# A change to a kernel

A Trainium2 kernel in raw Bass. Each change is traced through the code before it is run; then its result is given, and at the end why.

## The inputs

The reference program's inputs, by name, type and shape:

~~~text
r_last_memory: float32 [512, 512]
r_all_memory: float32 [512, 200, 512]
r_mask: int32 [512, 50]
L0_rec_item_matrix_transpose: float32 [1024, 12500]
L0_rec_We: float32 [512, 512]
L0_rec_Ue: float32 [512, 512]
L0_rec_Ve: float32 [1, 512]
~~~

## The kernel

This version passes the check below.

~~~python
from contextlib import ExitStack
import numpy as np
import concourse.bass as bass
from concourse import mybir
ALU = mybir.AluOpType
ACT = mybir.ActivationFunctionType
AX_X = mybir.AxisListType.X
F32 = mybir.dt.float32
F32R = mybir.dt.float32r
BF16 = mybir.dt.bfloat16
I32 = mybir.dt.int32
U32 = mybir.dt.uint32
P = 128
MASKED = -1000000000.0
STEP_ROWS = 2
SLOTS = 4
CHUNK = 500
PIECE = 2
GROUP = 5
STORE_EVERY = 3
def wait(eng, sem, count):
    if not isinstance(count, int) or count > 0:
        eng.wait_ge(sem, count)
def attention_rank(nc, x_l, last_l, we_l, ue_l, ve_l, items_l, hist, out):
    STEPS, _, KT, COLS = x_l.shape
    S = COLS // STEP_ROWS
    B = last_l.shape[2]
    H = KT * P
    BODIES = STEPS // SLOTS
    BODY_ROWS = SLOTS * STEP_ROWS
    CHUNKS, PIECES = items_l.shape[0:2]
    ITEMS = CHUNKS * CHUNK
    HIST = hist.shape[1]
    ROW_TILES = B // P
    HALVES = 2
    RT = ROW_TILES // HALVES
    HALF = RT * P
    GROUPS = CHUNKS // GROUP
    CT = PIECES * PIECE
    COLUMNS = ROW_TILES * HIST
    SCATTER_BODIES = COLUMNS // SLOTS
    ZERO_PARTS = 2
    ZERO_BODIES = ROW_TILES * ZERO_PARTS // SLOTS
    SCATTER_FROM = ZERO_BODIES + 3
    assert B == STEPS * STEP_ROWS == BODIES * BODY_ROWS and CHUNKS == GROUPS * GROUP
    assert CT == 2 * KT and SLOTS == KT and SCATTER_BODIES * SLOTS == COLUMNS and SCATTER_FROM + SCATTER_BODIES < BODIES
    mask_bias = nc.dram_tensor("mask_bias", (B * ITEMS, 1), BF16, kind="Internal").ap()
    mask_rows = mask_bias.rearrange("(b i) o -> b (i o)", b=B)
    with ExitStack() as ctx:
        def sb(name, shape, dt):
            return ctx.enter_context(nc.sbuf_tensor(name, shape, dt))
        def sem(name):
            return ctx.enter_context(nc.semaphore(name))
        def shared(name, shape, dt):
            start = -(-nc.sbuf_base // 32) * 32
            tensor = sb(name, shape, dt)
            taken = [start]
            def under(name, shape, dt):
                at = taken[0]
                taken[0] = at + 4 * int(np.prod(shape[1:]))
                assert taken[0] <= start + 4 * int(np.prod(tensor.shape[1:]))
                return nc.alloc_sbuf_tensor_at(name, shape, dt, offset=at)
            return tensor, under
        we_at = -(-nc.sbuf_base // 32) * 32
        probs, under_probs = shared("probs", [P, RT, ITEMS], F32)
        th = [under_probs(f"th{s}", [P, KT, COLS], F32) for s in range(2)]
        we_raw = nc.alloc_sbuf_tensor_at("we_raw", [P, KT, H], F32, offset=we_at)
        x = [under_probs(f"x{s}", [P, KT, COLS], F32) for s in range(SLOTS)]
        x_hi = [under_probs(f"x_hi{s}", [P, KT, COLS], F32R) for s in range(2)]
        x_lo = [under_probs(f"x_lo{s}", [P, KT, COLS], F32R) for s in range(2)]
        ue_hi = under_probs("ue_hi", [P, KT, H], F32R)
        ue_lo = under_probs("ue_lo", [P, KT, H], F32R)
        q_t = under_probs("q_t", [P, KT, B], F32)
        weighted = under_probs("weighted", [P, 2, COLS], F32)
        weighted_hi = under_probs("weighted_hi", [P, 2, COLS], F32R)
        weighted_lo = under_probs("weighted_lo", [P, 2, COLS], F32R)
        cat_hi = sb("cat_hi", [P, CT, B], F32R)
        cat_lo = sb("cat_lo", [P, CT, B], F32R)
        item = sb("item", [P, PIECES, PIECE, CHUNK], F32)
        item_hi, under_item_hi = shared("item_hi", [P, PIECES, PIECE, CHUNK], F32R)
        item_lo, under_item_lo = shared("item_lo", [P, PIECES, PIECE, CHUNK], F32R)
        last = under_item_hi("last", [P, KT, B], F32)
        ue_raw = under_item_lo("ue_raw", [P, KT, H], F32)
        masks = sb("masks", [P, RT, CHUNK], BF16)
        raw_logits = sb("raw_logits", [P, RT, CHUNK], F32)
        attn = sb("attn", [P, 2, COLS], F32)
        ones_f = sb("ones_f", [P, P], F32)
        ones = sb("ones", [P, P], F32R)
        ve = sb("ve", [P, KT], F32)
        q_now = sb("q_now", [P, KT, BODY_ROWS], F32)
        ctx_now = sb("ctx_now", [P, KT, BODY_ROWS], F32)
        denom_now = sb("denom_now", [P, BODY_ROWS], F32)
        denom_rec = sb("denom_rec", [P, BODY_ROWS], F32)
        ctx_norm = sb("ctx_norm", [P, KT, BODY_ROWS], F32)
        ctx_hi = sb("ctx_hi", [P, KT, BODY_ROWS], F32R)
        neg_max = sb("neg_max", [P, 2, STEP_ROWS], F32)
        hist_i = under_item_lo("hist_i", [P, ROW_TILES, HIST], I32)
        hist_f = under_item_lo("hist_f", [P, ROW_TILES, HIST], F32)
        hist_t = under_item_lo("hist_t", [P, ROW_TILES, HIST], F32)
        row_base = under_item_lo("row_base", [P, ROW_TILES, HIST], F32)
        where = sb("where", [P, COLUMNS], U32)
        where_now = sb("where_now", [P, SLOTS], U32)
        where_body = sb("where_body", [P, SLOTS], U32)
        zero = sb("zero", [P, 1], U32)
        masked_const = sb("masked_const", [P, 1], BF16)
        chunk_neg_max = sb("chunk_neg_max", [P, HALVES, RT, CHUNKS], F32)
        chunk_sum = sb("chunk_sum", [P, HALVES, RT, CHUNKS], F32)
        chunk_factor = sb("chunk_factor", [P, HALVES, RT, CHUNKS], F32)
        chunk_scale = sb("chunk_scale", [P, HALVES, RT, CHUNKS], F32)
        row_neg_max = sb("row_neg_max", [P, HALVES, RT], F32)
        row_sum = sb("row_sum", [P, HALVES, RT], F32)
        row_rec = sb("row_rec", [P, HALVES, RT], F32)
        junk = sb("junk", [P, HALVES, RT, CHUNKS], F32)
        k_ps = ctx.enter_context(nc.psum_tensor("k_ps", [P, KT, 512], F32))
        score_ps = ctx.enter_context(nc.psum_tensor("score_ps", [P, 2, 512], F32))
        logit_ps = ctx.enter_context(nc.psum_tensor("logit_ps", [P, RT, 512], F32))
        we_loaded = [sem(f"we_loaded{k}") for k in range(KT)]
        ue_loaded = sem("ue_loaded")
        ve_loaded = sem("ve_loaded")
        last_loaded = [sem(f"last_loaded{k}") for k in range(KT)]
        hist_loaded = sem("hist_loaded")
        x_loaded = [sem(f"x_loaded{s}") for s in range(SLOTS)]
        ones_set = sem("ones_set")
        zeros_set = sem("zeros_set")
        mask_zeroed = sem("mask_zeroed")
        where_step = sem("where_step")
        where_copied = sem("where_copied")
        scattered = sem("scattered")
        mask_complete = sem("mask_complete")
        q_made = sem("q_made")
        q_copied = sem("q_copied")
        q_staged = sem("q_staged")
        ue_hi_made = sem("ue_hi_made")
        ue_lo_made = sem("ue_lo_made")
        x_hi_made = sem("x_hi_made")
        x_lo_made = sem("x_lo_made")
        keys_made = sem("keys_made")
        tanh_made = sem("tanh_made")
        weighted_made = sem("weighted_made")
        weighted_hi_made = sem("weighted_hi_made")
        weighted_lo_made = sem("weighted_lo_made")
        scores_made = sem("scores_made")
        neg_max_made = sem("neg_max_made")
        attn_made = sem("attn_made")
        ctx_made = sem("ctx_made")
        denom_rec_made = sem("denom_rec_made")
        ctx_normalised = sem("ctx_normalised")
        ctx_hi_made = sem("ctx_hi_made")
        ctx_split = sem("ctx_split")
        cat_hi_made = sem("cat_hi_made")
        cat_lo_made = sem("cat_lo_made")
        item_loaded = [sem(f"item_loaded{p}") for p in range(PIECES)]
        item_hi_made = [sem(f"item_hi_made{p}") for p in range(PIECES)]
        item_lo_made = [sem(f"item_lo_made{p}") for p in range(PIECES)]
        mask_loaded = [sem(f"mask_loaded{r}") for r in range(RT)]
        logits_made = [sem(f"logits_made{r}") for r in range(RT)]
        item_used = [sem(f"item_used{p}") for p in range(PIECES - 1)] + [logits_made[RT - 1]]
        logits_out = [sem(f"logits_out{r}") for r in range(RT)]
        neg_made = [sem(f"neg_made{r}") for r in range(RT)]
        exp_made = [sem(f"exp_made{r}") for r in range(RT)]
        row_max_made = sem("row_max_made")
        factor_made = sem("factor_made")
        sum_made = sem("sum_made")
        rec_made = sem("rec_made")
        scale_made = sem("scale_made")
        scaled_pool = sem("scaled_pool")
        scaled_dve = sem("scaled_dve")
        scaled_act = sem("scaled_act")
        stored_a = sem("stored_a")
        stored_sp = sem("stored_sp")
        stored_act = sem("stored_act")
        out_halves = out.rearrange("(h r p) i -> h p r i", h=HALVES, r=RT)
        def rows_of(half, rt):
            return slice((half * RT + rt) * P, (half * RT + rt + 1) * P)
        block = ctx.enter_context(nc.Block())
        @block.sync
        def _(sp):
            for k in range(KT):
                sp.dma_start(last[:, k], last_l[:, k]).then_inc(last_loaded[k], 16)
            sp.dma_start(x[0][:], x_l[0]).then_inc(x_loaded[0], 16)
            sp.dma_start(x[1][:], x_l[1]).then_inc(x_loaded[1], 16)
            sp.dma_start(hist_i[:], hist.rearrange("(r p) j -> p r j", p=P)).then_inc(hist_loaded, 16)
            for s in range(2, SLOTS):
                sp.dma_start(x[s][:], x_l[s]).then_inc(x_loaded[s], 16)
            def load_x(i, u):
                sp.wait_ge(ctx_made, (i * SLOTS + (u + 1 - SLOTS)) * STEP_ROWS)
                sp.dma_start(x[u][:], x_l[i * SLOTS + u]).then_inc(x_loaded[u], 16)
            sp.wait_ge(zeros_set, 1)
            zeros = item[:].rearrange("p a b c -> p (a b c)").bitcast(BF16)
            width = ITEMS // ZERO_PARTS
            for n in range(ROW_TILES * ZERO_PARTS):
                load_x(1 + n // SLOTS, n % SLOTS)
                r, c = divmod(n, ZERO_PARTS)
                sp.dma_start(mask_rows[r * P:(r + 1) * P, c * width:(c + 1) * width],
                             zeros[:, 0:width]).then_inc(mask_zeroed, 16)
            with sp.Fori(1 + ZERO_BODIES, BODIES) as i:
                for u in range(SLOTS):
                    load_x(i, u)
            sp.wait_ge(mask_zeroed, 16 * ZERO_PARTS * ROW_TILES)
            for pc in range(PIECES):
                sp.dma_start(item[:, pc], items_l[0, pc]).then_inc(item_loaded[pc], 16)
            for half in range(HALVES):
                with sp.Fori(1 if half == 0 else 0, CHUNKS) as c:
                    for pc in range(PIECES):
                        sp.wait_ge(item_hi_made[pc], c + half * CHUNKS)
                        sp.wait_ge(item_lo_made[pc], c + half * CHUNKS)
                        sp.dma_start(item[:, pc], items_l[c, pc]).then_inc(item_loaded[pc], 16)
            for g in range(GROUPS):
                sp.wait_ge(scaled_dve, g + 2)
                cols = slice(g * GROUP * CHUNK, (g + 1) * GROUP * CHUNK)
                sp.dma_start(out[rows_of(HALVES - 1, 0), cols], probs[:, 0, cols]).then_inc(stored_sp, 16)
            sp.wait_ge(stored_sp, 16 * GROUPS)
        @block.gpsimd
        def _(pool):
            nc.gpsimd.memset(item[:], 0.0).then_inc(zeros_set, 1)
            nc.gpsimd.memset(ones_f[:], 1.0).then_inc(ones_set, 1)
            nc.gpsimd.memset(ctx_norm[:], 0.0).then_inc(ctx_split, 1)
            nc.gpsimd.memset(masked_const[:], MASKED).then_inc(where_step, 1)
            nc.gpsimd.memset(zero[:], 0).then_inc(where_step, 1)
            for r in range(ROW_TILES):
                nc.gpsimd.iota(row_base[:, r], pattern=[[0, HIST]], base=r * P * ITEMS,
                               channel_multiplier=ITEMS,
                               allow_small_or_imprecise_dtypes=True).then_inc(where_step, 1)
            done = [2 + ROW_TILES]
            def link(instruction):
                instruction.then_inc(where_step, 1)
                done[0] += 1
                pool.wait_ge(where_step, done[0])
            outside = float(B * ITEMS + 1)
            pool.wait_ge(hist_loaded, 16)
            link(nc.gpsimd.tensor_scalar(hist_t[:], hist_i[:], 0.0, float(ITEMS), ALU.is_lt, ALU.mult))
            link(nc.gpsimd.tensor_copy(hist_f[:], hist_i[:]))
            link(nc.gpsimd.tensor_tensor(hist_f[:], hist_f[:], hist_t[:], ALU.add))
            link(nc.gpsimd.tensor_scalar(hist_t[:], hist_f[:], 0.0, None, ALU.is_ge))
            link(nc.gpsimd.tensor_tensor(row_base[:], row_base[:], hist_f[:], ALU.add))
            link(nc.gpsimd.tensor_scalar(hist_f[:], hist_f[:], float(ITEMS), None, ALU.is_lt))
            link(nc.gpsimd.tensor_tensor(hist_t[:], hist_t[:], hist_f[:], ALU.mult))
            link(nc.gpsimd.tensor_scalar(row_base[:], row_base[:], -outside, None, ALU.add))
            link(nc.gpsimd.tensor_tensor(row_base[:], row_base[:], hist_t[:], ALU.mult))
            link(nc.gpsimd.tensor_scalar(where[:], row_base[:].rearrange("p r j -> p (r j)"),
                                         outside, None, ALU.add))
            def stage_q(i):
                rows = slice(i * BODY_ROWS, (i + 1) * BODY_ROWS) if isinstance(i, int) \
                    else bass.ds(i * BODY_ROWS, BODY_ROWS)
                nc.gpsimd.tensor_copy(q_now[:], q_t[:, :, rows]).then_inc(q_staged, 1)
            pool.wait_ge(q_copied, KT)
            stage_q(0)
            def copies(i, last_body=False):
                if not last_body:
                    pool.wait_ge(tanh_made, (i + 1) * (SLOTS * KT))
                    stage_q(i + 1)
                rows = bass.ds(i * BODY_ROWS, BODY_ROWS)
                pool.wait_ge(ctx_hi_made, i + 1)
                nc.gpsimd.tensor_copy(cat_hi[:, KT:CT, rows], ctx_hi[:])
                nc.gpsimd.tensor_tensor(cat_lo[:, KT:CT, rows], ctx_norm[:], ctx_hi[:].bitcast(F32),
                                        ALU.subtract).then_inc(ctx_split, 1)
            last_place = nc.gpsimd.to_reg(B * ITEMS - 1)
            with pool.Fori(0, SCATTER_FROM) as i:
                copies(i)
            pool.wait_ge(mask_zeroed, 16 * ZERO_PARTS * ROW_TILES)
            with pool.Fori(0, SCATTER_BODIES) as i:
                nc.gpsimd.tensor_copy(where_body[:], where[:, bass.ds(i * SLOTS, SLOTS)]).then_inc(where_copied, 1)
                pool.wait_ge(where_copied, 1)
                for s in range(SLOTS):
                    nc.gpsimd.tensor_tensor(where_now[:, s:s + 1], where_body[:, s:s + 1], zero[:],
                                            ALU.add).then_inc(where_copied, 1)
                    pool.wait_ge(where_copied, 2 + s)
                    nc.gpsimd.indirect_dma_start(
                        out=mask_bias, out_offset=bass.IndirectOffsetOnAxis(ap=where_now[:, s:s + 1], axis=0),
                        in_=masked_const[:], in_offset=None,
                        bounds_check=last_place, oob_is_err=False).then_inc(scattered, 16)
                    pool.wait_ge(scattered, i * (16 * SLOTS) + 16 * (s + 1))
                copies(i + SCATTER_FROM)
                pool.sem_clear(where_copied)
            pool.sem_inc(mask_complete, 1)
            with pool.Fori(SCATTER_FROM + SCATTER_BODIES, BODIES - 1) as i:
                copies(i)
            copies(BODIES - 1, last_body=True)
            pool.wait_ge(scale_made, RT)
            for g in range(GROUPS):
                if g == 0:
                    pool.wait_ge(scaled_dve, 1)
                    pool.wait_ge(scaled_act, 1)
                else:
                    pool.wait_ge(item_used[0], CHUNKS + STORE_EVERY * g)
                for r in range(RT if g > 0 else 0):
                    p = probs[:, r].rearrange("p (c i) -> p c i", i=CHUNK)[:, g * GROUP:(g + 1) * GROUP]
                    scale = chunk_scale[:, 0, r, g * GROUP:(g + 1) * GROUP]
                    nc.gpsimd.tensor_tensor(p, p, scale.unsqueeze(2).to_broadcast([P, GROUP, CHUNK]),
                                            ALU.mult).then_inc(scaled_pool, 1)
                wait(pool, scaled_pool, RT * g)
                wait(pool, stored_a, 16 * g)
                cols = slice(g * GROUP * CHUNK, (g + 1) * GROUP * CHUNK)
                pool.dma_start(out_halves[0, :, :, cols], probs[:, :, cols]).then_inc(stored_a, 16)
            pool.wait_ge(stored_a, 16 * GROUPS)
        @block.scalar
        def _(act):
            for k in range(KT):
                act.dma_start(we_raw[:, k], we_l[:, k]).then_inc(we_loaded[k], 16)
            act.dma_start(ue_raw[:], ue_l).then_inc(ue_loaded, 16)
            act.dma_start(ve[:], ve_l).then_inc(ve_loaded, 16)
            act.wait_ge(ones_set, 1)
            nc.scalar.activation(ones[:], ones_f[:], ACT.Copy).then_inc(ones_set, 1)
            def split_x(i, u):
                act.wait_ge(x_loaded[u % SLOTS], (i + 1) * 16)
                wait(act, keys_made, (i * SLOTS + (u - 1)) * KT)
                for k in (slice(0, KT // 2), slice(KT // 2, KT)):
                    nc.scalar.activation(x_hi[u % 2][:, k], x[u % SLOTS][:, k], ACT.Copy).then_inc(x_hi_made, 1)
            def split_item(n, pc):
                act.wait_ge(item_loaded[pc], (n + 1) * 16)
                wait(act, item_used[pc], n)
                nc.scalar.activation(item_hi[:, pc], item[:, pc], ACT.Copy).then_inc(item_hi_made[pc], 1)
            def split_weighted(i, u):
                act.wait_ge(weighted_made, (i * SLOTS + u) * KT)
                wait(act, scores_made, i * SLOTS + (u - 2))
                nc.scalar.activation(weighted_hi[:, (u - 1) % 2], weighted[:, (u - 1) % 2],
                                     ACT.Copy).then_inc(weighted_hi_made, 1)
            def attention(i, u):
                act.wait_ge(neg_max_made, i * SLOTS + u)
                wait(act, ctx_made, (i * SLOTS + (u - 2)) * STEP_ROWS)
                if u == 1:
                    wait(act, denom_rec_made, i)
                for g in range(STEP_ROWS):
                    cols = slice(g * S, (g + 1) * S)
                    row = (u - 1) % SLOTS * STEP_ROWS + g
                    nc.scalar.activation(attn[:, (u - 1) % 2, cols], score_ps[:, (u - 1) % 2, cols], ACT.Exp,
                                         bias=neg_max[:, (u - 1) % 2, g:g + 1],
                                         accum_out=denom_now[:, row:row + 1]).then_inc(attn_made, 1)
            def tanh(i, u, m):
                act.wait_ge(keys_made, (i * SLOTS + u) * KT + (m + 1))
                wait(act, weighted_made, (i * SLOTS + (u - 2)) * KT + (m + 1))
                for g in range(STEP_ROWS):
                    cols = slice(g * S, (g + 1) * S)
                    row = u * STEP_ROWS + g
                    made = nc.scalar.activation(th[u % 2][:, m, cols], k_ps[:, m, cols], ACT.Tanh,
                                                bias=q_now[:, m, row:row + 1])
                made.then_inc(tanh_made, 1)
            def step(i, u, first=False, final=False):
                if not first:
                    split_weighted(i, u)
                if not final:
                    split_x(i + (u + 1) // SLOTS, (u + 1) % SLOTS)
                else:
                    split_item(0, 0)
                    split_item(0, 1)
                if u == 0:
                    act.wait_ge(q_staged, i + 1)
                tanh(i, u, 0)
                tanh(i, u, 1)
                if not first:
                    attention(i, u)
                for m in range(2, KT):
                    tanh(i, u, m)
            split_x(0, 0)
            act.wait_ge(ue_loaded, 16)
            for m in range(KT):
                nc.scalar.activation(ue_hi[:, m], ue_raw[:, m], ACT.Copy).then_inc(ue_hi_made, 1)
            for u in range(SLOTS):
                step(0, u, first=(u == 0))
                act.wait_ge(last_loaded[u], 16)
                nc.scalar.activation(cat_hi[:, u], last[:, u], ACT.Copy).then_inc(cat_hi_made, 1)
            with act.Fori(1, BODIES - 1) as i:
                for u in range(SLOTS):
                    step(i, u)
            for u in range(SLOTS):
                step(BODIES - 1, u, final=(u == SLOTS - 1))
            split_weighted(BODIES, 0)
            def load_mask(half, rt, c):
                act.dma_start(masks[:, rt], mask_rows[rows_of(half, rt), bass.ds(c * CHUNK, CHUNK)]) \
                   .then_inc(mask_loaded[rt], 16)
            def exponentiate(half, rt, c, next_mask=True):
                act.wait_ge(neg_made[rt], c + (half * CHUNKS + 1))
                nc.scalar.activation(probs[:, rt, bass.ds(c * CHUNK, CHUNK)], raw_logits[:, rt], ACT.Exp,
                                     bias=chunk_neg_max[:, half, rt, bass.ds(c, 1)],
                                     accum_out=chunk_sum[:, half, rt, bass.ds(c, 1)]).then_inc(exp_made[rt], 1)
                if next_mask:
                    load_mask(half, rt, c + 1)
            for pc in range(2, PIECES):
                split_item(0, pc)
            act.wait_ge(mask_complete, 1)
            for rt in range(RT):
                load_mask(0, rt, 0)
            attention(BODIES, 0)
            def chunk(half, c, last_of_half=False, last_of_all=False, stored=None):
                n = c + half * CHUNKS
                if not last_of_all:
                    for pc in range(PIECES - 1):
                        split_item(n + 1, pc)
                if stored is not None:
                    act.wait_ge(stored_a, stored)
                exponentiate(half, 0, c, not last_of_half)
                if not last_of_all:
                    split_item(n + 1, PIECES - 1)
                exponentiate(half, 1, c, not last_of_half)
            def factors(half):
                act.wait_ge(row_max_made, half + 1)
                for rt in range(RT):
                    nc.scalar.activation(chunk_factor[:, half, rt], chunk_neg_max[:, half, rt], ACT.Exp,
                                         scale=-1.0, bias=row_neg_max[:, half, rt:rt + 1]).then_inc(factor_made, 1)
            def scale_group(half, g):
                for c in range(g * GROUP, (g + 1) * GROUP):
                    p = probs[:, 1, c * CHUNK:(c + 1) * CHUNK]
                    scaled = nc.scalar.activation(p, p, ACT.Copy, scale=chunk_scale[:, half, 1, c:c + 1])
                scaled.then_inc(scaled_act, 1)
            with act.Fori(0, CHUNKS - 1) as c:
                chunk(0, c)
            chunk(0, CHUNKS - 1, last_of_half=True)
            for rt in range(RT):
                load_mask(1, rt, 0)
            factors(0)
            act.wait_ge(scale_made, RT)
            scale_group(0, 0)
            with act.Fori(0, GROUPS - 1) as g:
                for c in range(GROUP):
                    chunk(1, g * GROUP + c, stored=(g * 16 + 16 if c == 0 else None))
            for c in range(CHUNKS - GROUP, CHUNKS):
                chunk(1, c, last_of_half=(c == CHUNKS - 1), last_of_all=(c == CHUNKS - 1),
                      stored=(GROUPS * 16 if c == CHUNKS - GROUP else None))
            factors(1)
            act.wait_ge(scale_made, RT * HALVES)
            for g in range(GROUPS):
                scale_group(1, g)
                act.wait_ge(scaled_act, g + 2)
                cols = slice(g * GROUP * CHUNK, (g + 1) * GROUP * CHUNK)
                act.dma_start(out[rows_of(1, 1), cols], probs[:, 1, cols]).then_inc(stored_act, 16)
            act.wait_ge(stored_act, 16 * GROUPS)
        @block.vector
        def _(dve):
            def split_x(i, u):
                for n, k in enumerate((slice(0, KT // 2), slice(KT // 2, KT))):
                    dve.wait_ge(x_hi_made, i * (SLOTS * 2) + (u * 2 + n + 1))
                    nc.vector.tensor_tensor(x_lo[u % 2][:, k], x[u % SLOTS][:, k], x_hi[u % 2][:, k].bitcast(F32),
                                            ALU.subtract).then_inc(x_lo_made, 1)
            def split_weighted(i, u):
                dve.wait_ge(weighted_hi_made, i * SLOTS + u)
                nc.vector.tensor_tensor(weighted_lo[:, (u - 1) % 2], weighted[:, (u - 1) % 2],
                                        weighted_hi[:, (u - 1) % 2].bitcast(F32),
                                        ALU.subtract).then_inc(weighted_lo_made, 1)
            def weigh(i, u, m):
                dve.wait_ge(tanh_made, (i * SLOTS + u) * KT + (m + 1))
                w = weighted[:, u % 2]
                if m == 0:
                    made = nc.vector.tensor_scalar(w, th[u % 2][:, m], ve[:, m:m + 1], None, ALU.mult)
                else:
                    dve.wait_ge(weighted_made, (i * SLOTS + u) * KT + m)
                    made = nc.vector.scalar_tensor_tensor(w, th[u % 2][:, m], ve[:, m:m + 1], w,
                                                          ALU.mult, ALU.add)
                made.then_inc(weighted_made, 1)
            def maximum(i, u):
                dve.wait_ge(scores_made, i * SLOTS + u)
                s = score_ps[:, (u - 1) % 2, 0:COLS].rearrange("p (g s) -> p g s", g=STEP_ROWS)
                wait(dve, attn_made, (i * SLOTS + (u - 2)) * STEP_ROWS)
                nc.vector.tensor_reduce(neg_max[:, (u - 1) % 2], s, AX_X, ALU.max,
                                        negate=True).then_inc(neg_max_made, 1)
            def pool_memory(i, u, g):
                dve.wait_ge(attn_made, (i * SLOTS + (u - 1)) * STEP_ROWS + (g + 1))
                cols = slice(g * S, (g + 1) * S)
                row = (u - 1) % SLOTS * STEP_ROWS + g
                for k in range(KT):
                    xs = x[(u - 1) % SLOTS][:, k, cols]
                    made = nc.vector.tensor_tensor_reduce(xs, xs, attn[:, (u - 1) % 2, cols], 1.0, 0.0, ALU.mult,
                                                          ALU.add, ctx_now[:, k, row:row + 1])
                made.then_inc(ctx_made, 1)
            def split_item(n, pc):
                dve.wait_ge(item_hi_made[pc], n + 1)
                nc.vector.tensor_tensor(item_lo[:, pc], item[:, pc], item_hi[:, pc].bitcast(F32),
                                        ALU.subtract).then_inc(item_lo_made[pc], 1)
            def normalise(i):
                nc.vector.reciprocal(denom_rec[:], denom_now[:]).then_inc(denom_rec_made, 1)
                dve.wait_ge(denom_rec_made, i)
                dve.wait_ge(ctx_made, i * (SLOTS * STEP_ROWS))
                dve.wait_ge(ctx_split, i)
                nc.vector.tensor_tensor(ctx_norm[:], ctx_now[:],
                                        denom_rec[:].unsqueeze(1).to_broadcast([P, KT, BODY_ROWS]),
                                        ALU.mult).then_inc(ctx_normalised, 1)
                dve.wait_ge(ctx_normalised, i)
                nc.vector.tensor_copy(ctx_hi[:], ctx_norm[:]).then_inc(ctx_hi_made, 1)
            def step(i, u, first=False, final=False):
                if not first:
                    split_weighted(i, u)
                if not final:
                    split_x(i + (u + 1) // SLOTS, (u + 1) % SLOTS)
                else:
                    split_item(0, 0)
                    split_item(0, 1)
                weigh(i, u, 0)
                if not first:
                    maximum(i, u)
                weigh(i, u, 1)
                if not first:
                    pool_memory(i, u, 0)
                weigh(i, u, 2)
                if not first:
                    pool_memory(i, u, 1)
                if u == 0 and not first:
                    normalise(i)
                weigh(i, u, 3)
            split_x(0, 0)
            dve.wait_ge(ue_loaded, 16)
            for m in range(KT):
                dve.wait_ge(ue_hi_made, m + 1)
                nc.vector.tensor_tensor(ue_lo[:, m], ue_raw[:, m], ue_hi[:, m].bitcast(F32),
                                        ALU.subtract).then_inc(ue_lo_made, 1)
            for m in range(KT):
                dve.wait_ge(q_made, m + 1)
                nc.vector.tensor_copy(q_t[:, m], k_ps[:, m]).then_inc(q_copied, 1)
            dve.wait_ge(ve_loaded, 16)
            for u in range(SLOTS):
                step(0, u, first=(u == 0))
                dve.wait_ge(cat_hi_made, u + 1)
                nc.vector.tensor_tensor(cat_lo[:, u], last[:, u], cat_hi[:, u].bitcast(F32),
                                        ALU.subtract).then_inc(cat_lo_made, 1)
            with dve.Fori(1, BODIES - 1) as i:
                for u in range(SLOTS):
                    step(i, u)
            for u in range(SLOTS):
                step(BODIES - 1, u, final=(u == SLOTS - 1))
            split_weighted(BODIES, 0)
            def take_logits(half, rt, c):
                n = c + half * CHUNKS
                dve.wait_ge(logits_made[rt], n + 1)
                dve.wait_ge(mask_loaded[rt], n * 16 + 16)
                wait(dve, exp_made[rt], n)
                nc.vector.tensor_tensor(raw_logits[:, rt], masks[:, rt], logit_ps[:, rt, 0:CHUNK],
                                        ALU.add).then_inc(logits_out[rt], 1)
                dve.wait_ge(logits_out[rt], n + 1)
                nc.vector.tensor_reduce(chunk_neg_max[:, half, rt, bass.ds(c, 1)], raw_logits[:, rt], AX_X,
                                        ALU.max, negate=True).then_inc(neg_made[rt], 1)
            for pc in range(2, PIECES):
                split_item(0, pc)
            maximum(BODIES, 0)
            for g in range(STEP_ROWS):
                pool_memory(BODIES, 0, g)
            normalise(BODIES)
            def chunk(half, c, last_of_all=False):
                n = c + half * CHUNKS
                if not last_of_all:
                    split_item(n + 1, 0)
                    split_item(n + 1, 1)
                take_logits(half, 0, c)
                if not last_of_all:
                    split_item(n + 1, 2)
                take_logits(half, 1, c)
                if not last_of_all:
                    split_item(n + 1, 3)
            def scales(half):
                for rt in range(RT):
                    dve.wait_ge(neg_made[rt], (half + 1) * CHUNKS)
                nc.vector.tensor_reduce(row_neg_max[:, half], chunk_neg_max[:, half], AX_X,
                                        ALU.min).then_inc(row_max_made, 1)
                dve.wait_ge(factor_made, RT * (half + 1))
                for rt in range(RT):
                    dve.wait_ge(exp_made[rt], (half + 1) * CHUNKS)
                    nc.vector.tensor_tensor_reduce(junk[:, half, rt], chunk_factor[:, half, rt],
                                                   chunk_sum[:, half, rt], 1.0, 0.0, ALU.mult, ALU.add,
                                                   row_sum[:, half, rt:rt + 1]).then_inc(sum_made, 1)
                dve.wait_ge(sum_made, RT * (half + 1))
                nc.vector.reciprocal(row_rec[:, half], row_sum[:, half]).then_inc(rec_made, 1)
                dve.wait_ge(rec_made, half + 1)
                for rt in range(RT):
                    nc.vector.tensor_scalar(chunk_scale[:, half, rt], chunk_factor[:, half, rt],
                                            row_rec[:, half, rt:rt + 1], None, ALU.mult).then_inc(scale_made, 1)
            def scale_group(half, g):
                for c in range(g * GROUP, (g + 1) * GROUP):
                    p = probs[:, 0, c * CHUNK:(c + 1) * CHUNK]
                    scaled = nc.vector.tensor_scalar(p, p, chunk_scale[:, half, 0, c:c + 1], None, ALU.mult)
                scaled.then_inc(scaled_dve, 1)
            chunk(0, 0)
            with dve.Fori(1, CHUNKS) as c:
                chunk(0, c)
            scales(0)
            dve.wait_ge(scale_made, RT)
            scale_group(0, 0)
            with dve.Fori(0, CHUNKS - 1) as c:
                chunk(1, c)
            chunk(1, CHUNKS - 1, last_of_all=True)
            scales(1)
            dve.wait_ge(scale_made, RT * HALVES)
            for g in range(GROUPS):
                scale_group(1, g)
        @block.tensor
        def _(pe):
            for k in range(KT):
                pe.wait_ge(we_loaded[k], 16)
                pe.wait_ge(last_loaded[k], 16)
                for m in range(KT):
                    made = nc.tensor.matmul(k_ps[:, m, :], we_raw[:, k, m * P:(m + 1) * P], last[:, k],
                                            start=(k == 0), stop=(k == KT - 1))
                    if k == KT - 1:
                        made.then_inc(q_made, 1)
            def keys(i, u, m):
                if isinstance(i, int) and i == 0 and u == 0:
                    pe.wait_ge(q_copied, m + 1)
                wait(pe, tanh_made, (i * SLOTS + (u - 1)) * KT + (m + 1))
                hi, lo = x_hi[u % 2], x_lo[u % 2]
                for k in range(KT):
                    w = slice(m * P, (m + 1) * P)
                    for n, (weights, moving) in enumerate(((ue_hi, hi), (ue_hi, lo), (ue_lo, hi))):
                        made = nc.tensor.matmul(k_ps[:, m, 0:COLS], weights[:, k, w], moving[:, k],
                                                start=(k == 0 and n == 0), stop=(k == KT - 1 and n == 2))
                made.then_inc(keys_made, 1)
            def scores(i, u):
                pe.wait_ge(weighted_hi_made, i * SLOTS + u)
                pe.wait_ge(weighted_lo_made, i * SLOTS + u)
                wait(pe, attn_made, (i * SLOTS + (u - 2)) * STEP_ROWS)
                b = (u - 1) % 2
                nc.tensor.matmul(score_ps[:, b, 0:COLS], ones[:], weighted_hi[:, b], start=True, stop=False)
                nc.tensor.matmul(score_ps[:, b, 0:COLS], ones[:], weighted_lo[:, b], start=False,
                                 stop=True).then_inc(scores_made, 1)
            def step(i, u, first=False):
                pe.wait_ge(x_hi_made, i * (SLOTS * 2) + (u + 1) * 2)
                pe.wait_ge(x_lo_made, i * (SLOTS * 2) + (u + 1) * 2)
                keys(i, u, 0)
                keys(i, u, 1)
                if not first:
                    scores(i, u)
                keys(i, u, 2)
                keys(i, u, 3)
            pe.wait_ge(ones_set, 2)
            pe.wait_ge(ue_hi_made, KT)
            pe.wait_ge(ue_lo_made, KT)
            for u in range(SLOTS):
                step(0, u, first=(u == 0))
            with pe.Fori(1, BODIES) as i:
                for u in range(SLOTS):
                    step(i, u)
            def products(half, c, pieces, rt, n):
                for pc in pieces:
                    for k in range(PIECE):
                        tile = pc * PIECE + k
                        w = slice((half * RT + rt) * P, (half * RT + rt + 1) * P)
                        for a, (weights, moving) in enumerate(((cat_hi, item_hi), (cat_hi, item_lo),
                                                               (cat_lo, item_hi))):
                            made = nc.tensor.matmul(logit_ps[:, rt, 0:CHUNK], weights[:, tile, w], moving[:, pc, k],
                                                    start=(tile == 0 and a == 0), stop=(tile == CT - 1 and a == 2))
                    if rt == RT - 1:
                        made.then_inc(item_used[pc], 1)
                return made
            def chunk(half, c, first=False):
                n = c + half * CHUNKS
                for part in range(2):
                    pieces = range(part * PIECES // 2, (part + 1) * PIECES // 2)
                    if first and part == 0:
                        pe.wait_ge(cat_hi_made, KT)
                        pe.wait_ge(cat_lo_made, KT)
                    if first and part == 1:
                        scores(BODIES, 0)
                        pe.wait_ge(ctx_split, BODIES // HALVES + 1)
                    for pc in pieces:
                        pe.wait_ge(item_hi_made[pc], n + 1)
                        pe.wait_ge(item_lo_made[pc], n + 1)
                    for rt in range(RT):
                        if part == 0:
                            wait(pe, logits_out[rt], n)
                        made = products(half, c, pieces, rt, n)
                        if part == 1 and rt < RT - 1:
                            made.then_inc(logits_made[rt], 1)
            chunk(0, 0, first=True)
            with pe.Fori(1, CHUNKS) as c:
                chunk(0, c)
            pe.wait_ge(ctx_split, BODIES + 1)
            with pe.Fori(0, CHUNKS) as c:
                chunk(1, c)
def kernel(r_last_memory, r_all_memory, r_mask, L0_rec_item_matrix_transpose, L0_rec_We, L0_rec_Ue, L0_rec_Ve):
    import concourse.bacc as bacc
    from concourse.bass_utils import run_bass_kernel_spmd
    B, S, H = r_all_memory.shape
    ITEMS = L0_rec_item_matrix_transpose.shape[1]
    KT = H // P
    chunks = ITEMS // CHUNK
    def features_first(w):
        return np.ascontiguousarray(np.asarray(w).reshape(-1, KT, P).transpose(2, 1, 0))
    x = np.asarray(r_all_memory).reshape(B // STEP_ROWS, STEP_ROWS * S, KT, P).transpose(0, 3, 2, 1)
    items = np.asarray(L0_rec_item_matrix_transpose).reshape(2, H, chunks, CHUNK)[::-1]
    items = items.reshape(2 * KT // PIECE, PIECE, P, chunks, CHUNK).transpose(3, 0, 2, 1, 4)
    arrays = {
        "x_l": np.ascontiguousarray(x),
        "last_l": features_first(r_last_memory),
        "we_l": features_first(L0_rec_We),
        "ue_l": features_first(L0_rec_Ue),
        "ve_l": features_first(L0_rec_Ve)[:, :, 0],
        "items_l": np.ascontiguousarray(items),
        "hist": np.ascontiguousarray(np.asarray(r_mask)),
    }
    nc = bacc.Bacc("TRN2", target_bir_lowering=False, num_devices=1)
    args = {name: nc.dram_tensor(name, a.shape, mybir.dt.from_np(a.dtype), kind="ExternalInput").ap()
            for name, a in arrays.items()}
    out = nc.dram_tensor("probs_out", (B, ITEMS), F32, kind="ExternalOutput").ap()
    attention_rank(nc, out=out, **args)
    result = run_bass_kernel_spmd(nc, [arrays], core_ids=[0])
    return result.results[0]["probs_out"]
~~~

## The check

Each version is built for the chip and then run in the instruction-level simulator with its race detector on. The run must end, and the outputs must be finite and agree with the reference within bounds. A version can fail by a data race, a semaphore race, a deadlock, NaN or inf, wrong values, a read of memory that it has not written, or a refusal by the build. The simulator fills memory that was never written with NaN and refuses most reads of bytes that still belong to an earlier tile.

## Change 1, to the kernel above

~~~diff
--- before.py
+++ after.py
@@ -136,6 +136,7 @@
         x_lo_made = sem("x_lo_made")
         keys_made = sem("keys_made")
         tanh_made = sem("tanh_made")
+        weighed_first = sem("weighed_first")
         weighted_made = sem("weighted_made")
         weighted_hi_made = sem("weighted_hi_made")
         weighted_lo_made = sem("weighted_lo_made")
@@ -311,7 +312,7 @@
                 wait(act, item_used[pc], n)
                 nc.scalar.activation(item_hi[:, pc], item[:, pc], ACT.Copy).then_inc(item_hi_made[pc], 1)
             def split_weighted(i, u):
-                act.wait_ge(weighted_made, (i * SLOTS + u) * KT)
+                act.wait_ge(weighted_made, (i * SLOTS + u) * (KT - 1))
                 wait(act, scores_made, i * SLOTS + (u - 2))
                 nc.scalar.activation(weighted_hi[:, (u - 1) % 2], weighted[:, (u - 1) % 2],
                                      ACT.Copy).then_inc(weighted_hi_made, 1)
@@ -328,13 +329,19 @@
                                          accum_out=denom_now[:, row:row + 1]).then_inc(attn_made, 1)
             def tanh(i, u, m):
                 act.wait_ge(keys_made, (i * SLOTS + u) * KT + (m + 1))
-                wait(act, weighted_made, (i * SLOTS + (u - 2)) * KT + (m + 1))
+                if m > 0:
+                    wait(act, weighted_made, (i * SLOTS + (u - 2)) * (KT - 1) + m)
                 for g in range(STEP_ROWS):
                     cols = slice(g * S, (g + 1) * S)
                     row = u * STEP_ROWS + g
                     made = nc.scalar.activation(th[u % 2][:, m, cols], k_ps[:, m, cols], ACT.Tanh,
                                                 bias=q_now[:, m, row:row + 1])
                 made.then_inc(tanh_made, 1)
+            def weigh_first(i, u):
+                act.wait_ge(tanh_made, (i * SLOTS + u) * KT + 1)
+                wait(act, weighted_lo_made, i * SLOTS + (u - 1))
+                nc.scalar.activation(weighted[:, u % 2], th[u % 2][:, 0], ACT.Copy,
+                                     scale=ve[:, 0:1]).then_inc(weighed_first, 1)
             def step(i, u, first=False, final=False):
                 if not first:
                     split_weighted(i, u)
@@ -347,6 +354,7 @@
                     act.wait_ge(q_staged, i + 1)
                 tanh(i, u, 0)
                 tanh(i, u, 1)
+                weigh_first(i, u)
                 if not first:
                     attention(i, u)
                 for m in range(2, KT):
@@ -355,6 +363,7 @@
             act.wait_ge(ue_loaded, 16)
             for m in range(KT):
                 nc.scalar.activation(ue_hi[:, m], ue_raw[:, m], ACT.Copy).then_inc(ue_hi_made, 1)
+            act.wait_ge(ve_loaded, 16)
             for u in range(SLOTS):
                 step(0, u, first=(u == 0))
                 act.wait_ge(last_loaded[u], 16)
@@ -439,13 +448,12 @@
             def weigh(i, u, m):
                 dve.wait_ge(tanh_made, (i * SLOTS + u) * KT + (m + 1))
                 w = weighted[:, u % 2]
-                if m == 0:
-                    made = nc.vector.tensor_scalar(w, th[u % 2][:, m], ve[:, m:m + 1], None, ALU.mult)
+                if m == 1:
+                    dve.wait_ge(weighed_first, i * SLOTS + (u + 1))
                 else:
-                    dve.wait_ge(weighted_made, (i * SLOTS + u) * KT + m)
-                    made = nc.vector.scalar_tensor_tensor(w, th[u % 2][:, m], ve[:, m:m + 1], w,
-                                                          ALU.mult, ALU.add)
-                made.then_inc(weighted_made, 1)
+                    dve.wait_ge(weighted_made, (i * SLOTS + u) * (KT - 1) + (m - 1))
+                nc.vector.scalar_tensor_tensor(w, th[u % 2][:, m], ve[:, m:m + 1], w,
+                                               ALU.mult, ALU.add).then_inc(weighted_made, 1)
             def maximum(i, u):
                 dve.wait_ge(scores_made, i * SLOTS + u)
                 s = score_ps[:, (u - 1) % 2, 0:COLS].rearrange("p (g s) -> p g s", g=STEP_ROWS)
@@ -483,7 +491,6 @@
                 else:
                     split_item(0, 0)
                     split_item(0, 1)
-                weigh(i, u, 0)
                 if not first:
                     maximum(i, u)
                 weigh(i, u, 1)
~~~

### Trace

1. The diff, hunk by hunk.
 - A semaphore `weighed_first` is added.
 - ACT `split_weighted` waits for `(i * SLOTS + u) * (KT - 1)` on `weighted_made`.
 - ACT `tanh` loses its `weighted_made` wait for m == 0 and has a new count for m > 0. A new ACT `weigh_first` writes `weighted[:, u % 2]` from `th[u % 2][:, 0]` and `ve[:, 0:1]`.
 - ACT `step` calls `weigh_first` between `tanh(i, u, 1)` and `attention`.
 - ACT waits for `ve_loaded` before its first step.
 - DVE `weigh` handles only m = 1..3, with new counts.
 - DVE `step` loses `weigh(i, u, 0)`, so `maximum` comes first.
 Below, G = i*4+u is the step number, with KT = SLOTS = 4.

2. Is every user of `weighted_made` converted from four to three per step? DVE now increments at m = 1, 2, 3, so step G ends at 3G+3. The waits are in ACT `split_weighted`, ACT `tanh` and DVE `weigh`. `split_weighted` at G needs step G-1 complete, which is 3G: 3 at G=1, 12 at i=1,u=0, and 12*BODIES in `split_weighted(BODIES, 0)`. All three are exact, and PE and Pool never wait on this semaphore.

3. Inside DVE `weigh`, m=2 waits for 3G+1, the increment of m=1, and m=3 waits for 3G+2. Each in-place read of `w` therefore has a completion wait. m=1 waits for `weighed_first` at G+1; ACT increments once per step, so G=0 gives 1, G=4 gives 5, and the last step gives 4*BODIES. The first read of `w` follows the ACT write.

4. `tanh` for m > 0 overwrites `th[G%2][:, m]`, last read by DVE at step G-2. That read's increment is number 3(G-2)+m. At G=2, m=1 the wait is 1. At G=1, m=3 it is 0 and skipped, rightly, because slot 1 has no earlier reader. At i=1,u=0,m=3 it is 9, the third increment of step 2.

5. Does the missing m=0 wait leave `th[G%2][:, 0]` open? DVE no longer reads that column, since the only m=0 call is removed. The remaining reader is ACT's `weigh_first` of G-2. At the start of step G, `split_weighted` waits for `weighted_made` 3G, whose increments followed DVE's wait on `weighed_first` at G. So `weigh_first` of G-1, and of G-2 before it, has completed. For G=1 the slot is new; at G=2 the wait is 6 and covers G=0 and 1. The WAR closes without leaning on queue order.

6. `weigh_first` writes `weighted[:, G%2]`. Its former contents, from step G-2, are read by ACT `split_weighted` at G-1 and by DVE `split_weighted` at G-1, which raises `weighted_lo_made` to G-1. The new wait is `i * SLOTS + (u - 1)`, exactly G-1. DVE's subtraction itself waited for `weighted_hi_made` at G-1, so the ACT read is covered too. At G=0 and G=1 the counts are -1 and 0 and are skipped on fresh slots. At i=1,u=0 it is 3. PE reads only `weighted_hi` and `weighted_lo`, so it has no claim on these bytes.

7. `weigh_first` reads `th[..., 0]` written just before on the same engine. The Trainium skill's VectorE page reports a same-engine read-after-write going stale, naming a ScalarE case as well. Here `act.wait_ge(tanh_made, (i * SLOTS + u) * KT + 1)` waits for the m=0 increment: value 1 at G=0, 17 at G=4. That increment is attached to the second row's activation, after the first row's on a strict FIFO queue. The read is closed.

8. Are the operands legal and written? `ve` is a [P, KT] fp32 SBUF tensor and `ve[:, 0:1]` is a [P, 1] pointer scale, a form the ScalarE page allows. `scale_group` already uses ACT.Copy with such a scale. The DMA into `ve` signals `ve_loaded` with 16, waited for before `step(0, 0)`. DVE retains its own wait. The output is fp32, and the value `th*ve` is the same product in fp32, so the sum is unchanged beyond rounding.

9. The removed DVE block took its tanh_made wait at 4G+1. `weigh` m=1 waits for 4G+2, and `maximum` does not touch `th`. `maximum` reads `score_ps` after `scores_made` G and writes `neg_max` after `attn_made` (G-2)*2; both waits are its own. PE's next write of that score bank waits for the attention of that bank. No bank conflict opens.

10. Does moving `maximum` first make a cycle? DVE at G waits for `scores(G)`. PE needs keys m=0,1 of G, fed by x splits from step G-1 and tanh m=0,1 of G-1, then the hi and lo splits at G, made at the top of the ACT and DVE steps. None waits for a weigh of G. ACT's `tanh(G, 1)` needs a weigh of G-2, and `weigh_first(G)` needs the lo split of G-1, already past since `split_weighted(G)` needed the weighs of G-1. `weigh_first` precedes `attention`, so DVE's `weigh` m=1 is freed without needing DVE. `attention(G)` then needs `neg_max_made` G, which DVE issued before that weigh, and `ctx_made` and (at u == 1) `denom_rec_made` counts that DVE made in earlier steps. No cycle.

11. Do `weighted` and `th`, under `probs`, stay safe at the tail? The first exponential waits for `neg_made[0]` at 1, produced by DVE after its last weigh and lo split, which themselves follow the last `weigh_first`. At the head, `we_raw` overlaps the `th` area; `tanh` waits for `keys_made`, behind PE's q matmuls. That is intact for m=0.

12. Semaphore races: `weighed_first` has only ACT increments; `weighted_lo_made` only DVE's, with ACT as an added waiter. No clear is added. One more semaphore leaves the total under the 256 on the core, of which some are reserved. Counts times 3 in a `Fori` are ordinary expressions, like `c * CHUNK`.

13. Nothing found fails. The riskiest new access is ACT's write of `weighted[:, u % 2]` against DVE's lo subtraction two steps back, closed by `wait(act, weighted_lo_made, i * SLOTS + (u - 1))`. Next is the unguarded tanh m=0, closed through `split_weighted`. The forecast is a pass.

Verdict before the run: it passes the check (chance of passing: 94 in 100).

### Result

The version passed the check.

## Why change 1 passed

A near version failed with a data race:

~~~text
RaceCondition: Single-core race (core 0)
READ(ve) without proper synchronization with prior op WRITE(ve) that updates ve_loaded to 16, but this READ only waited on ve_loaded >= 0. The prior op is SDMA packets on HWDGE queue of Activation (qActDynamicHW) engines 0,1,2,3,4,5,6,7,8,9,10,11,12,13,14,15 (#5 on engine 0).
Prior Instruction I-460 : ACT DMACopy out=[dt.float32@ve_set:[[4, 128], [1, 4]]] in=[dt.float32@ve_l_set:[[4, 128], [1, 4]]] queue=qActDynamicHW mode=Copy oob_is_err=True cce_op=AluOpType.bypass single_packet=False ant_dge_precooked=True  update:S[ve_loaded]+=16
[cut]
~~~

From that version to this one:

~~~diff
--- before.py
+++ after.py
@@ -364,4 +364,5 @@
             for m in range(KT):
                 nc.scalar.activation(ue_hi[:, m], ue_raw[:, m], ACT.Copy).then_inc(ue_hi_made, 1)
+            act.wait_ge(ve_loaded, 16)
             for u in range(SLOTS):
                 step(0, u, first=(u == 0))
~~~

The easiest place to break was the new ACT read of `ve`. `weigh_first` takes `scale=ve[:, 0:1]`, while in the starting kernel only DVE read `ve`, behind `dve.wait_ge(ve_loaded, 16)`. That wait holds DVE's queue, not ACT's. ACT issues the load itself with `act.dma_start(ve[:], ve_l).then_inc(ve_loaded, 16)`, but issuing a DMA is not completing it. The Trainium skill's DMA page says the data has landed only at the full increment, so `act.wait_ge(ue_loaded, 16)` on the load issued before does not cover `ve` either.

The line that closes it is `act.wait_ge(ve_loaded, 16)` before the first `step`. One wait suffices, because `ve` is loaded once and never rewritten.

The near version differs by that line alone. Its message names the write, I-460, the ACT DMA into `ve` on qActDynamicHW, and says the READ "only waited on ve_loaded >= 0". The reading instruction is cut; it is likely the first `weigh_first`.

Another new access, the write of `weighted[:, u % 2]`, is held by `wait(act, weighted_lo_made, i * SLOTS + (u - 1))`. The three increments of `weighted_made` per step match its new counts. No version without these is shown: not run.

The trace in hindsight. Step 8 decided the point that the near run tests: it found the load of `ve`, its 16 and the ACT wait before `step(0, 0)`. Steps 2 to 7 and 10 carry the rest: recounts, buffer reuse, the same-engine read of `th`, and the cycle.

Step 13 is false in "DVE's lo subtraction two steps back": for `weigh_first` of step G that subtraction is issued in step G-1, one step back, as step 6 has it; it is the contents that date from G-2.

The pass settles, for the simulator, the doubts over the unguarded m == 0 tanh, the moved `maximum` and the tail reuse of the `probs` area. It settles nothing about the chip.

To carry over. When work moves to another engine, check each operand it reads there, constants loaded once included, for a wait on that engine's own queue; having issued the load, or waiting for a load issued before it, does not count.
